# A change to a kernel

A Trainium2 kernel in Tile. Each change is traced through the code before it is run; then its result is given, and at the end why.

## The inputs

From the reference program:

~~~python
kernel_name = 'mk_cond_resid_d1_seqx_r4_d36b50'
def setup_inputs(seed: int=0):
    np.random.seed(seed)
    _w = jnp.asarray
    def _rec_inputs():
        import jax
        import jax.numpy as jnp
        _rk = jax.random.key(seed)
        x = -0.0005207 + 1.001 * jax.random.normal(jax.random.fold_in(_rk, 1), (8, 512, 256), jnp.float32)
        _lenS = 512 - jax.random.randint(jax.random.fold_in(_rk, 7), (8,), 0, max(1, 512 // 4) + 1, jnp.int32)
        _lenS2 = 512 - jax.random.randint(jax.random.fold_in(_rk, 8), (8,), 0, max(1, 512 // 4) + 1, jnp.int32)
        fside_Bx8_0 = jax.random.uniform(jax.random.fold_in(_rk, 11), (8, 8), jnp.float32, 0.0, 0.556406)
        condB_sharedgateprob = jax.random.uniform(jax.random.fold_in(_rk, 12), (8,), jnp.float32, 0.0, 0.794948)
        return (x, fside_Bx8_0, condB_sharedgateprob)
    x, fside_Bx8_0, condB_sharedgateprob = _rec_inputs()
    def _L0_cond_setup():
        import jax, jax.numpy as jnp
        import numpy as np
        E, B, S, D, F = (8, 2, 256, 256, 1024)
        key = jax.random.key(seed)
        ks = jax.random.split(key, 9)
        sc_d = 1.0 / np.sqrt(D)
        sc_f = 1.0 / np.sqrt(F)
        hidden_states = jax.random.normal(ks[0], (B, S, D), dtype=jnp.float32)
        gating_probs = jax.nn.softmax(jax.random.normal(ks[1], (B, E), dtype=jnp.float32), axis=-1)
        shared_gate_prob = jax.nn.sigmoid(jax.random.normal(ks[2], (B, 1), dtype=jnp.float32))
        Wg = jax.random.normal(ks[3], (E, D, F), dtype=jnp.float32) * sc_d
        Wu = jax.random.normal(ks[4], (E, D, F), dtype=jnp.float32) * sc_d
        Wd = jax.random.normal(ks[5], (E, F, D), dtype=jnp.float32) * sc_f
        Sg = jax.random.normal(ks[6], (D, F), dtype=jnp.float32) * sc_d
        Su = jax.random.normal(ks[7], (D, F), dtype=jnp.float32) * sc_d
        Sd = jax.random.normal(ks[8], (F, D), dtype=jnp.float32) * sc_f
        return {'hidden_states': hidden_states, 'gating_probs': gating_probs, 'shared_gate_prob': shared_gate_prob, 'Wg': Wg, 'Wu': Wu, 'Wd': Wd, 'Sg': Sg, 'Su': Su, 'Sd': Sd}
    _L0_cond_all = _L0_cond_setup()
    _L0_cond_in = {k: v for k, v in _L0_cond_all.items() if k in ('Wg', 'Wu', 'Wd', 'Sg', 'Su', 'Sd')}
    del _L0_cond_all
    return {'x': x, 'fside_Bx8_0': fside_Bx8_0, 'condB_sharedgateprob': condB_sharedgateprob, 'L0_cond_Wg': _L0_cond_in['Wg'], 'L0_cond_Wu': _L0_cond_in['Wu'], 'L0_cond_Wd': _L0_cond_in['Wd'], 'L0_cond_Sg': _L0_cond_in['Sg'], 'L0_cond_Su': _L0_cond_in['Su'], 'L0_cond_Sd': _L0_cond_in['Sd']}
~~~

## The kernel

This version passes the check below. Parts that the changes do not touch are left out, as marked.

~~~python
from contextlib import ExitStack
import concourse.bass as bass
import concourse.tile as tile
from concourse import mybir
from concourse.bass import ts
from concourse.masks import make_identity
from concourse._compat import with_exitstack
F32 = mybir.dt.float32
AF = mybir.ActivationFunctionType
ALU = mybir.AluOpType
PSUM = bass.MemoryType.PSUM
@with_exitstack
def kernel_body(
    ctx: ExitStack,
# ... lines 15 to 25 left out
):
    nc = tc.nc
    B, S, D = x.shape
    E, _, F = Wg.shape
    P = 128
    NT = S // P
    NE = E + 1
    NI = 4
# ... lines 34 to 36 left out
    PAIRS = ((1, 0), (0, 2), (3, 0), (1, 2), (3, 1), (3, 2))
    STARRED = 3
    OCT = (5, 6, 7)
    CO = tuple(c - 0.5 for c in CI)
    THREE = (("p0", "q0", 0, 1), ("p1", "q1", 2, 3), ("p2", "q2", "p3", "q3", 4, 5))
    HOSTS = {
        5: ((1, 0), (1, 1), (2, 0)),
        6: ((2, 1), (3, 0), (3, 1)),
        7: ((4, 0), (4, 1), (8, 0)),
    }
    PASSES = (
        "0a 0b 1a 1b 2a 2b 3a 3b 4a 4b 8a 5a 5b 6a 6b 7a 7b 8b",
        "0a 0b 1a 1b 2a 5a 5b 2b 3a 6a 6b 3b 4a 7a 7b 4b 8a 8b",
    )
    ACROSS = [(i, NI + j) for j in range(NI) for i in range(NI)]
    OWN = (0, 1, 2, 3)
    const = ctx.enter_context(tc.tile_pool(name="const", bufs=1))
    wpool = ctx.enter_context(tc.tile_pool(name="w", bufs=6))
    atpool = ctx.enter_context(tc.tile_pool(name="at", bufs=2))
    upool = ctx.enter_context(tc.tile_pool(name="u", bufs=3))
    xpool = ctx.enter_context(tc.tile_pool(name="xp", bufs=4))
    vpool = ctx.enter_context(tc.tile_pool(name="v", bufs=3))
# ... lines 59 to 67 stand in the diff
    dpool = ctx.enter_context(tc.tile_pool(name="d", bufs=2))
    iopool = ctx.enter_context(tc.tile_pool(name="io", bufs=4))
    dram = ctx.enter_context(
        tc.tile_pool(name="dram", bufs=1, space=bass.MemoryType.DRAM)
    )
    ps_g = ctx.enter_context(tc.tile_pool(name="ps_g", bufs=3, space=PSUM))
    ps_o = ctx.enter_context(tc.tile_pool(name="ps_o", bufs=1, space=PSUM))
    ident = const.tile([P, P], F32, name="ident")
    make_identity(nc, ident)
    gp = nc.gpsimd
    ve = nc.vector
    def weights(e):
        return (Wg[e], Wu[e], Wd[e]) if e < E else (Sg, Su, Sd)
    coef = const.tile([P, NE, B], F32, name="coef")
    NG = B * E + B
    NB = -(-NG // 32)
    gates_in = zpool.tile([P, 4, NB * 32], F32, tag="z", name="gates_in")
    gall = const.tile([P, NB * 32], F32, name="gall")
    gt = gall[:, 0 : B * E].rearrange("p (b e) -> p b e", e=E)
    sgt = gall[:, B * E : NG]
    def load_gates():
        ve.memset(gates_in[:, 0], 0.0)
# ... lines 90 to 103 left out
    def make_coef():
        rest = const.tile([P, B], F32, name="rest")
        gp.tensor_scalar(rest, sgt, -1.0, 1.0, ALU.mult, ALU.add)
        for e in range(E):
            gp.tensor_tensor(coef[:, e, :], gt[:, :, e], rest, ALU.mult)
        gp.tensor_copy(coef[:, E, :], sgt)
# ... lines 110 to 114 left out
    held = [False, False]
# ... lines 116 to 121 left out
        return ps_o.tile([P, S], F32, tag=f"po{k}", name=name), k
# ... lines 123 to 127 left out
    def load_rows(pool, tag, b, first=False):
        rows = []
        for c in range(2):
# ... lines 131 to 136 left out
            rows.append(t)
# ... lines 138 to 142 left out
    def load_turned(to, b):
        at = x[b].rearrange("(c r t) d -> r t c d", r=32, t=NT)
        for k in (1, 0):
            for q in range(4):
                nc.sync.dma_start(
                    to[k][ts(q, 32)].rearrange("r (t c d) -> r t c d", t=NT, d=32),
                    at[:, :, :, ts(4 * k + q, 32)],
                )
    def first_products(u, rows, spare):
        xt = xhub[0, 0] = xpool.tile([P, 2, S], F32, tag="x", name="x0_0")
        banks = []
        for k in range(2):
            pt, n = new_po(f"ptx0_0_{k}")
            turned[n] = True
            banks.append(pt)
# ... lines 158 to 191 left out
                    for t in range(2):
                        nc.tensor.transpose(
                            at[:, 2 * c + t], rows[i][c][:, t, ts(k, P)], ident
                        )
            for n_, k in enumerate((1, 0)):
                pt = banks[k]
                if k == 1:
                    nc.scalar.copy(xt[:, 1], pt)
                else:
                    ve.scalar_tensor_tensor(
                        xt[:, 0], xt[:, 1], -CI[i], pt, ALU.mult, ALU.add
                    )
                if n_ == 1:
                    xhub[h, i] = xt
                yield
    pin = tc.keep_in_program_order
    in_use = [0]
    IO = 4
    def form_tile(name="form", shape=(P, 2, S)):
        in_use[0] += 1
        return iopool.tile(list(shape), F32, tag="io", name=name)
    def drop(n=1):
        in_use[0] -= n
    second_pass = [False]
    ARRIVE, SETTLE, LEAVE = (4, 4), (4, 6), (2, 4)
    def wait(n):
        for _ in range(n[second_pass[0]] if isinstance(n, tuple) else n):
            yield
    def prepare_hubs(h):
        for i in range(NI):
            to = xdram[h, i] = dram.tile([P, 2, S], F32, tag=f"xd{h}_{i}", name=f"xd{h}_{i}")
            rows = [
                zpool.tile([P, S], F32, tag="z", name=f"xin{i}_{k}_{h}") for k in range(2)
            ]
            load_turned(rows, NI * h + i)
            yield from wait(4)
            yield 1
            both = form_tile()
            for k in (1, 0):
                yield "v"
                pin(ve.transpose(both[:, k], rows[k]))
                if k == 0 and CI[i] != 0.0:
                    yield "v"
                    pin(ve.scalar_tensor_tensor(
                        both[:, 0], both[:, 1], -CI[i], both[:, 0], ALU.mult, ALU.add
                    ))
            yield from wait(1)
            for k in (1, 0):
                pin(nc.sync.dma_start(to[:, k], both[:, k]))
            if not OCT:
                made_hubs.append(i)
                drop()
# ... lines 244 to 246 left out
            pin(ve.scalar_tensor_tensor(
# ... lines 248 to 251 left out
            pin(nc.sync.dma_start(xodram[i], both))
            made_hubs.append(i)
            drop()
    def one_op(to, a, b, op):
        if second_pass[0]:
            yield "p"
            gp.tensor_tensor(to, a, b, op)
        else:
            yield "v"
            pin(ve.tensor_tensor(to, a, b, op))
    def differences_of(key, at, pairs):
        for p in pairs:
# ... lines 264 to 266 left out
            to = dram.tile([P, 3, S], F32, tag=name, name=name)
            t = {}
            yield 2
            for n in (i, j):
                t[n] = form_tile()
                pin(nc.sync.dma_start(t[n], at[n]))
            yield from wait(ARRIVE)
            v, B_i, B_j = t[i][:, 0], t[i][:, 1], t[j][:, 1]
            yield from one_op(v, v, t[j][:, 0], ALU.subtract)
            if d != 1.0 and second_pass[0]:
                yield "p"
                gp.tensor_scalar_mul(v, v, 1.0 / d)
            elif d != 1.0:
                yield
                pin(nc.scalar.mul(v, v, 1.0 / d))
            yield from one_op(B_j, v, B_j, ALU.add)
            yield "p"
            gp.tensor_tensor(B_i, v, B_i, ALU.add)
            yield from wait(SETTLE)
            for k, made in enumerate((v, B_j, B_i)):
                pin(nc.sync.dma_start(to[:, k], made))
            scratch[key, p] = to
            yield from wait(LEAVE)
            drop(2)
    def prepare(h, half):
        while len(made_hubs) < NI:
            yield
        yield from differences_of(h, [xdram[h, i] for i in range(NI)], range(half, len(PAIRS), 2))
# ... lines 295 to 297 left out
    def prepare_across(half):
        for n in range(NI, 2 * NI):
            while len(made_hubs) <= n - NI:
# ... lines 301 to 303 left out
            if n not in hubs_of:
                hubs_of[n] = [form_tile(), False]
                pin(nc.sync.dma_start(hubs_of[n][0], xodram[n - NI]))
                yield from wait(ARRIVE)
                hubs_of[n][1] = True
            hub = hubs_of[n][0]
            while not hubs_of[n][1]:
                yield
            for i in (half, half + 2):
                q = NI * (n - NI) + i
                to = dram.tile([P, 3, S], F32, tag=f"xsX_{q}", name=f"xsX_{q}")
                yield 1
                f = form_tile()
                if n == NI:
                    to_x = xdram[0, i] = dram.tile([P, 2, S], F32, tag=f"xd0_{i}", name=f"xd0_{i}")
                    pin(nc.sync.dma_start(to_x, xhub[0, i]))
                yield "v"
                pin(ve.tensor_sub(f[:, 0], xhub[0, i][:, 0], hub[:, 0]))
                yield
                pin(nc.scalar.mul(f[:, 0], f[:, 0], 1.0 / (CI[i] - CO[n - NI])))
                yield "v"
                pin(ve.tensor_add(f[:, 1], f[:, 0], hub[:, 1]))
                pin(nc.sync.dma_start(to[:, 0], f[:, 0]))
                yield from wait(LEAVE)
                pin(nc.sync.dma_start(to[:, 1], f[:, 1]))
                yield from wait(1)
                yield "p"
                gp.tensor_tensor(f[:, 0], f[:, 0], xhub[0, i][:, 1], ALU.add)
                yield from wait(SETTLE)
                pin(nc.sync.dma_start(to[:, 2], f[:, 0]))
                scratch["X", q] = to
                drop()
                yield
            drop(hubs_of[n].count(None))
            hubs_of[n].append(None)
    def row_across(u, n):
        yield 2
        halves = [form_tile() for _ in range(2)]
        for k in range(NI):
            pin(nc.sync.dma_start(halves[k // 2][:, k % 2], u.oct["h", n, NI + k]))
        yield from wait(ARRIVE)
        for t in halves:
            yield "p"
            gp.tensor_tensor(t[:, 0], t[:, 0], t[:, 1], ALU.add)
        yield "p"
        to = halves[0][:, 0]
        gp.tensor_tensor(to, to, halves[1][:, 0], ALU.add)
        yield from wait(SETTLE)
        pin(nc.sync.dma_start(kept_tile(u, ("rows", n), [P, S]), to))
        yield from wait(LEAVE)
        drop(2)
    def difference_across(u, p):
        i, j = PAIRS[p]
        both = {}
        yield 2
        for n in (j, i):
            both[n] = form_tile()
            pin(nc.sync.dma_start(both[n], u.oct["P", NI + n]))
        yield from wait(ARRIVE)
        for m in range(2):
            yield "p"
            gp.tensor_tensor(both[j][:, m], both[j][:, m], both[i][:, m], ALU.subtract)
        yield from wait(SETTLE)
        pin(nc.sync.dma_start(kept_tile(u, ("f", p), [P, 2, S]), both[j]))
        yield from wait(LEAVE)
        drop(2)
    def load_x(h, i):
        xhub[h, i] = xpool.tile([P, 2, S], F32, tag="x", name=f"x{h}_{i}")
        nc.sync.dma_start(xhub[h, i], xdram[h, i])
    def x_difference(u, p):
        i, j = u.pairs[p]
        v = vpool.tile([P, S], F32, tag="v", name=f"v{u.name}_{p}")
        if (u.forms, p) not in scratch:
            assert u.kind not in ("X", "Z")
            d = CI[i] - CI[j]
            made = ve.tensor_sub(v, xhub[u.h, i][:, 0], xhub[u.h, j][:, 0])
            if p >= 2:
                tc.keep_in_program_order(made)
            elif d != 1.0:
                nc.scalar.mul(v, v, 1.0 / d)
        else:
            nc.sync.dma_start(v, scratch[u.forms, p][:, 0])
        u.V[p] = v
    def x_scaled(u, p):
        i, j = PAIRS[p]
        if CI[i] - CI[j] != 1.0:
            nc.scalar.mul(u.V[p], u.V[p], 1.0 / (CI[i] - CI[j]))
    def x_first_sum(u, p):
        b = u.VB[p] = bpool.tile([P, 2, S], F32, tag="b", name=f"b{u.name}_{p}")
        made = (gp if p == 4 else ve).tensor_tensor(
            b[:, 0], u.V[p], xhub[u.h, PAIRS[p][1]][:, 1], ALU.add
        )
        if p not in (0, 4):
            tc.keep_in_program_order(made)
    def x_sums(u, p):
        i, j = u.pairs[p]
        v = u.V[p]
        if (u.forms, p) not in scratch:
            if p not in u.VB:
                x_first_sum(u, p)
            b = u.VB[p]
            made = (gp if p < 5 else ve).tensor_tensor(
# ... lines 406 to 412 left out
            u.store.append((scratch[u.h, p], v, b))
# ... lines 414 to 416 left out
    def store_forms(u):
        for to, v, b in u.store:
            nc.sync.dma_start(to[:, 0], v)
            nc.sync.dma_start(to[:, 1:3], b)
# ... lines 421 to 435 left out
    class Unit:
        pass
    units = []
    for h in range(NH):
        for k, place in enumerate(PASSES[h].split()):
            e, g = int(place[0]), "ab".index(place[1])
# ... lines 442 to 447 left out
            u.Ps, u.Ds, u.f, u.bank, u.h_ = {}, {}, {}, {}, {}
            u.sg, u.rows, u.cols, u.X, u.store = {}, {}, {}, {}, []
# ... lines 450 to 453 left out
            u.C, u.pairs, u.forms = CI, PAIRS, h
            if u.kind == "X":
                u.C, u.pairs, u.forms = CI + CO, ACROSS, "X"
            elif u.kind == "Z":
                u.C, u.forms = CO, "Z"
            u.ca, u.opened, u.xo, u.P_, u.a2 = {}, {}, {}, {}, None
            units.append(u)
    octets = {}
    for u in units:
        u.nxt = next((v for v in units[u.n + 1 :] if v.kind != "L"), None)
        u.guest, u.seat = None, None
        u.roomy = u.kind == "N" and u.n + 3 < len(units) and u.nxt.kind != "Z"
# ... lines 466 to 468 left out
    for e, hosts in HOSTS.items():
        for k, (items, host) in enumerate(zip(THREE, hosts)):
            u = at_unit[(NH - 1,) + host]
            u.guest, u.seat, u.items = at_unit[NH - 1, e, 0], k, items
# ... lines 473 to 475 left out
    def remember(u, what, t, part=None, shape=None):
        if u.h or u.closes and what[0] not in ("w", "f"):
# ... lines 478 to 484 left out
        pin(nc.sync.dma_start(cache[key] if part is None else cache[key][:, part], t))
    def recall(u, what, t, part=None):
        at = cache[(u.e, u.g) + what]
        nc.sync.dma_start(t, at if part is None else at[:, part])
    def kept_tile(u, what, shape):
        if what not in u.oct:
            name = f"oct{u.e}_" + "_".join(str(k) for k in what)
            u.oct[what] = dram.tile(shape, F32, tag=name, name=name)
        return u.oct[what]
    def store_half(u, what, m, t):
        nc.sync.dma_start(kept_tile(u, what, [P, 2, S])[:, m], t)
    def store_feature(u, i, j, t):
        nc.sync.dma_start(kept_tile(u, ("h", i, j), [P, S]), t)
# ... lines 498 to 514 left out
    def scaled_d(u):
        u.a2 = dpool.tile([P, NI, P], F32, tag="a2", name=f"a2{u.name}", bufs=1)
        return nc.scalar.mul(u.a2, u.raw_d[:, :, 0:P], 2.0)
    def make_at(u, i):
        a, A = u.raw[i][:, :, 0], u.raw[i][:, :, 1]
        u.at[i] = A
        if u.C[i] == 0.0 or known(u, ("w", i)):
            return
        if u.C[i] % 1.0 and i not in u.ca:
            pin(scaled_w(u, i))
        if i in u.ca:
            gp.tensor_tensor(A, u.ca[i], A, ALU.add)
        else:
            at_of(A, u.C[i], a, A)
    def at_of(t, c, a, A):
        if c == -1.0:
            gp.tensor_tensor(t, A, a, ALU.subtract)
        else:
            gp.tensor_tensor(t, a, A, ALU.add)
            if c == 2.0:
                gp.tensor_tensor(t, t, a, ALU.add)
    def w_difference(u, p):
        i, j = u.pairs[p]
# ... lines 538 to 540 left out
        else:
            gp.tensor_tensor(U, u.at[i], u.at[j], ALU.subtract)
        u.U[p] = U
    def w_scaled(u, p):
        i, j = u.pairs[p]
        d = u.C[i] - u.C[j]
        W = bpool.tile([P, 2, 2, P], F32, tag="wb", name=f"wb{u.name}_{p}")
# ... lines 548 to 557 left out
    def w_combined(u, p):
# ... lines 559 to 562 left out
        gp.tensor_tensor(W[:, 0], u.U[p], a[0], ALU.subtract)
        gp.tensor_tensor(W[:, 1], a[1], u.U[p], ALU.subtract)
# ... lines 565 to 578 left out
    def make_ad(u):
        a, A = u.raw_d[:, :, 0:P], u.raw_d[:, :, P : 2 * P]
        t = A[:, 1:NI]
        if u.nxt is None:
            t = dpool.tile([P, NI - 1, P], F32, tag="a2", name=f"ad{u.name}", bufs=1)
        if u.n == 0:
            u.a2 = dpool.tile([P, NI, P], F32, tag="a2", name=f"a2{u.name}", bufs=1)
        have = u.nxt is not None and known(u, ("wd",))
        for i in range(NI):
            u.ad[i] = A[:, i]
            if CI[i] != 0.0 and not have:
                u.ad[i] = t[:, i - 1]
                if CI[i] == 2.0 and u.a2 is not None and u.n:
                    gp.tensor_tensor(u.ad[i], u.a2[:, i], A[:, i], ALU.add)
                else:
                    at_of(u.ad[i], CI[i], a[:, i], A[:, i])
        if u.n == 0:
            nc.scalar.mul(u.a2, a, 2.0)
    def d_forms(u, p):
        i, j = PAIRS[p]
        lo, hi = min(i, j), max(i, j)
        both = u.dforms[p] = upool.tile([P, 3, P], F32, tag="ud", name=f"ud{u.name}_{p}", bufs=5)
        U, W = both[:, 0], both[:, 1:3]
        u.Ud[p] = U
        u.Wd[p] = {lo: W[:, 0], hi: W[:, 1]}
        if known(u, ("d", p)):
            recall(u, ("d", p), both)
            return
        gp.tensor_tensor(U, u.ad[i], u.ad[j], ALU.subtract)
        at, d = U.unsqueeze(1).to_broadcast([P, 2, P]), CI[i] - CI[j]
        for c, a in ((2.0, u.a2), (1.0, u.raw_d)):
            while a is not None and d >= c:
                gp.tensor_tensor(W, at, a[:, lo : hi + 1 : hi - lo, 0:P], ALU.subtract)
# ... lines 612 to 618 stand in the diff
    def new_bank(u, m, name, spare=False):
        if spare and u.n == 0:
            turned[m] = False
            return ps_o.tile([P, S], F32, tag=f"po{m}", name=f"{name}{m}_{u.name}")
        return ps_g.tile([P, S], F32, tag=f"g{m}", name=f"{name}{m}_{u.name}")
    def finish(u, m, i, j, bank):
        if m == 0:
            s = spool.tile([P, S], F32, tag="sg", name=f"sg{i}{j}_{u.name}")
            nc.scalar.activation(s, bank, AF.Silu)
            u.sg[i, j] = s
        else:
            b = j if u.kind == "X" else NI * u.h + j
            t = hpool.tile([P, S], F32, tag="h", name=f"h{i}{j}_{u.name}")
            ve.scalar_tensor_tensor(
                t, u.sg[i, j], coef[:, u.e, b : b + 1], bank, ALU.mult, ALU.mult
            )
            if u.kind != "X":
                u.h_[i, j] = t
            elif i >= NI > j:
                u.h_[i - NI, j] = t
            else:
                store_feature(u, i, j, t)
                u.h_["far", i, j] = t
    def P_step(u, i, m):
# ... lines 643 to 652 left out
        if u.kind == "A":
            if i == 3:
                t = hpool.tile([P, S], F32, tag="h", name=f"P{i}{m}_{u.name}")
# ... lines 656 to 713 left out
        u.xo[n] = iopool.tile([P, 2, S], F32, tag="io", name=f"xo{u.name}_{n}")
# ... lines 715 to 718 left out
    def seed(u, p, ms=(0, 1)):
        i, j = u.pairs[p]
# ... lines 721 to 723 left out
    def R1_step(u, p, m):
        i, j = u.pairs[p]
        bank = u.bank[j, i, m]
        nc.tensor.matmul(
            bank, u.U[p][:, m], u.V[p], start=False, stop=True, skip_group_check=True
        )
        if (u.n, p, m) != (0, 5, 1):
            open_other(u, p, m)
    def open_other(u, p, m):
        i, j = u.pairs[p]
        other = new_bank(u, m, f"c{i}{j}")
        made = ve.tensor_sub(other, u.Ds[j, m], u.bank[j, i, m])
        u.bank[i, j, m] = other
        if (u.n, p, m) == (0, 5, 1):
            tc.keep_in_program_order(made)
    def R_step(u, p, m, r):
        i, j = u.pairs[p] if r == 0 else u.pairs[p][::-1]
        bank = u.bank[i, j, m]
        nc.tensor.matmul(
            bank, u.W[p][:, r, m], u.VB[p][:, r],
            start=False, stop=True, skip_group_check=True,
        )
        if r == 1:
            ve.tensor_add(bank, bank, u.Ds[j, m])
# ... lines 748 to 757 stand in the diff
        )
    def h_sums(u, p):
        i, j = u.pairs[p]
        if u.kind == "X":
            at = j - NI, i
            u.sums += [("rows", at[0], at), ("cols", at[1], at), ("far", j, ("far", i, j))]
            return
        if not starred(u, p):
            return
        if u.kind != "Z" or p > 0:
            h_difference(u, p)
        for k, l in ((i, j), (j, i)):
            for which, n in (("rows", k), ("cols", l)):
                u.sums.append((which, n, (k, l)))
    def add_sum(u):
        while u.sums:
            which, n, at = u.sums.pop(0)
            if which == "far":
                if at[1] == 0:
                    continue
                far_sum(u, n, at[1])
                return
            sums = getattr(u, which)
            first = n not in sums
            if first and u.kind == "X" and (which, n) not in u.opened:
                u.opened[which, n] = at
                continue
            if first:
                sums[n] = sumpool.tile(
                    [P, S], F32, tag="sum", name=f"{which}{n}_{u.name}"
                )
            other = u.h_[u.opened.get((which, n), (n, n))] if first else sums[n]
            gp.tensor_tensor(sums[n], other, u.h_[at], ALU.add)
            return
    def far_sum(u, n, i):
        if i == 1:
            if n % 2 == 0:
                u.far = form_tile(f"far{n}_{u.name}")
            u.fars[n] = u.far[:, n % 2]
# ... lines 797 to 803 stand in the diff
            add_sum(u)
    def starred(u, p):
        return u.n + 1 < len(units) or p < STARRED
    def closes(u, p):
        return ending(u) and starred(u, p) or u.n + 2 == len(units) and p >= STARRED
    def ending(u):
        return u.closes and u.h + 1 == NH
    kept = {}
    def keep(u, acc, *keys):
        for key in keys:
            if key in acc:
                kept[key] = dram.tile(
                    [P, S], F32, tag=f"kept{key[0]}{key[1]}", name=f"kept{key[0]}{key[1]}"
                )
                nc.sync.dma_start(kept[key], acc[key])
    DOWN_ACROSS = ("p0", 0, "p1", 1, 3, "p2", 2, 4, 5, "p3", "q0", "q1", "q2", "q3")
    def guest_loads(L, items):
        for what in items:
            if isinstance(what, str):
                which, n = "rows" if what[0] == "p" else "cols", int(what[1])
                getattr(L, which)[n] = load_kept(L, (which, n), sumpool, "sum")
                if n not in L.piece:
                    t = L.piece[n] = atpool.tile([P, D], F32, tag="at", name=f"wd{n}_{L.name}")
                    nc.sync.dma_start(t, cache[L.e, L.g, "wd"][:, n])
                    L.ad[n] = t[:, P : 2 * P]
                if what[0] == "p":
                    continue
            else:
                i, j = PAIRS[what]
                L.h_[i, j] = load_kept(L, ("h", i, NI + j), hpool, "h")
                L.h_[j, i] = load_kept(L, ("h", j, NI + i), dpool, "a2", 1)
                d_forms(L, what)
            yield
    def load_kept(u, what, pool, tag, bufs=None):
        t = pool.tile([P, S], F32, tag=tag, name="_".join(map(str, what)) + u.name, bufs=bufs)
        nc.sync.dma_start(t, u.oct[what])
        return t
    def look_ahead(u, items):
        if u.kind != "X":
            return
        for k, what in enumerate(items):
            if isinstance(what, int) and k < 2 and what not in u.X:
                if k == 0 or PAIRS[what] in u.h_ and PAIRS[what][::-1] in u.h_:
                    h_difference(u, what)
    def down(u, acc):
# ... lines 849 to 888 left out
            po, k = new_po(f"{key[0]}{key[1]}_{u.name}")
            turned[k] = False
            nc.tensor.matmul(po, w, b, start=True, stop=True)
            return po, k
        late = []
        def close_late(one=False):
            while late:
                p, i, d = late.pop(0)
                V = acc["V", p]
                if abs(d) == 1.0:
                    gp.tensor_tensor(
                        acc["b", i], acc["b", i], V, ALU.add if d > 0 else ALU.subtract
                    )
                else:
                    put(("b", i), V, 1.0 / d, True)
                    if one:
                        break
        def pair(p):
            i, j = PAIRS[p]
            d = CI[i] - CI[j]
            A, k = single(("r", p), u.Wd[p][i], u.h_[i, j])
            put(("B", j), A, 1.0)
# ... lines 911 to 918 stand in the diff
            else:
                if p in OWN:
                    o, full = seeded(("S", p), *args)
                    if not full:
                        ve.tensor_add(o, o, acc["S", p])
                else:
                    o, _ = single(("s", p), *args)
                put(("B", i), o, -1.0)
                put(("V", p), o, -1.0)
            yield
            nc.tensor.matmul(
                A, u.Ud[p], u.X[p], start=False, stop=True, skip_group_check=True
            )
            put(("V", p), A, 1.0)
            if closes(u, p):
                late.extend(((p, i, d), (p, j, -d)))
            held[k] = False
            po_next[0] = 1 - k
            if opened:
                keep(u, acc, ("V", p), ("S", p))
            yield
        if u.kind == "X":
            order = DOWN_ACROSS
        elif u.kind == "L":
            order = tuple(what for items in THREE for what in items)
        elif u.kind == "A":
            order = (0, 1, 2, 3, "p0", "q0", 4, 5, "q1", "p1", "q2", "p2", "q3", "p3")
        elif u.n + 1 < len(units):
            order = (0, 1, 2, 3, 4, "p0", "q0", 5, "q1", "p1", "q2", "p2", "q3", "p3")
        else:
            order = (0, 1, 2, "q1", "q2", "p1", "q0", "p2", "p0", "q3", "p3")
        if u.kind != "L":
            remember(u, ("wd",), u.raw_d)
        done = {}
# ... lines 953 to 958 stand in the diff
            if what[0] == "p":
                close_late()
            if what[0] == "p":
                flush_sums(u, "rows", i)
                done[what] = carried(
                    ("b", i), u.piece[i][:, 0:P] if u.piece else u.raw_d[:, i, 0:P], u.rows[i]
                )
            else:
                flush_sums(u, "cols", i)
                if u.kind == "L":
                    po = carried(("B", i), u.ad[i], u.cols[i])
                else:
                    po, _ = single(("q", i), u.ad[i], u.cols[i])
                    put(("B", i), po, 1.0)
                done[what] = po
                close_late(True)
            if opened:
                keep(u, acc, ("b" if what[0] == "p" else "B", i))
            if ending(u) and f"p{i}" in done and f"q{i}" in done:
                if CI[i] != 0.0:
                    put(("B", i), acc["b", i], -CI[i])
# ... lines 980 to 982 left out
    def turn_back(h, i, r):
        b = NI * h + i
        block = ends.pop((h, i, r))
# ... lines 986 to 991 left out
    def scaled_add(to, t, s):
        if abs(s) == 1.0:
            yield "p"
            gp.tensor_tensor(to, to, t, ALU.add if s > 0 else ALU.subtract)
        else:
            yield "v"
            pin(ve.scalar_tensor_tensor(to, t, s, to, ALU.mult, ALU.add))
    def close_rows(h, rows):
        for i in rows:
            yield 2
            y = form_tile(f"y{h}_{i}")
            for r in range(2):
                pin(nc.sync.dma_start(y[:, r], kept["bB"[r], i]))
            first = True
            for p, (k, j) in enumerate(PAIRS):
# ... lines 1007 to 1013 left out
                pin(nc.sync.dma_start(vs[:, 0], kept["V", p]))
                if p in OWN:
                    pin(nc.sync.dma_start(vs[:, 1], kept["S", p]))
                yield from wait(ARRIVE)
                if p in OWN:
                    yield "p"
                    gp.tensor_tensor(vs[:, 0], vs[:, 0], vs[:, 1], ALU.subtract)
                    if i == k:
                        yield "p"
                        gp.tensor_tensor(y[:, 1], y[:, 1], vs[:, 1], ALU.subtract)
                yield from scaled_add(y[:, 0], vs[:, 0], s)
                drop()
# ... lines 1026 to 1029 left out
            to = form_tile(f"to{h}_{i}")
            for r in range(2):
                yield "v"
                pin(ve.transpose(to[:, r], y[:, r]))
            drop()
            yield 1
            xr = form_tile(f"xr{h}_{i}", (P, S // 32, 2, 32))
            for q in range(4):
                pin(nc.sync.dma_start(xr[ts(q, 32)], squares(x, NI * h + i, q)))
            yield from wait(ARRIVE)
            for r in range(2):
                yield "p"
                gp.tensor_tensor(
                    xr[:, :, r], to[:, r].rearrange("p (c d) -> p c d", d=32), xr[:, :, r], ALU.add
                )
            drop()
            yield from wait(SETTLE)
            for q in range(4):
                pin(nc.sync.dma_start(squares(out, NI * h + i, q), xr[ts(q, 32)]))
            yield from wait(LEAVE)
            drop()
# ... lines 1051 to 1056 left out
    def add_x(h, i):
        lower, upper = (ends[h, i, r] for r in range(2))
        xt = turned_x.pop(i)
        gp.tensor_tensor(lower, lower, xt[:, 0], ALU.add)
        if CI[i] == 1.0:
            gp.tensor_tensor(lower, lower, xt[:, 1], ALU.add)
        elif CI[i] != 0.0:
            ve.scalar_tensor_tensor(lower, xt[:, 1], CI[i], lower, ALU.mult, ALU.add)
        gp.tensor_tensor(upper, upper, xt[:, 1], ALU.add)
    def cross(u, i, j, r, first):
# ... lines 1067 to 1069 left out
        nc.tensor.matmul(
            cross_banks[r], u.raw_d[:, i, ts(r, P)], u.h_[i, j],
# ... lines 1072 to 1076 left out
    def square_back(h, i):
        to = xpool.tile([P, 2, S], F32, tag="x", name=f"tq{h}_{i}")
        at = out[NI * h + i].rearrange("(c r t) d -> r t c d", r=32, t=NT)
        for r in range(2):
            ve.transpose(to[:, r], ends.pop((h, i, r)))
            for q in range(4):
                (nc.scalar if i and q % 2 else nc.sync).dma_start(
                    at[:, :, :, ts(4 * r + q, 32)],
                    to[ts(q, 32), r].rearrange("r (t c d) -> r t c d", t=NT, d=32),
# ... lines 1086 to 1096 left out
    def tail(u, i, j, first):
        for t in range(NT):
            bank, opens = tail_part(j, t)
            nc.tensor.matmul(
                bank, u.h_[i, j][:, ts(t, P)], u.raw_d[:, i],
# ... lines 1102 to 1115 left out
        for what in "Q00 Q01 P10 P11 P20 P21 Q10 Q11 Q20 Q21 P30 P31 R00 Q30 R01 Q31".split()
    ]
    OPENING_STEPS = HUB_STEPS[:10] + [("P", 3, 0), ("R", 0, 0), ("P", 3, 1), ("R", 0, 1)]
    def prepare_next(u, p):
        nxt = u.nxt
        if nxt.kind == "X":
# ... lines 1122 to 1138 left out
        elif p >= 2:
            load_w(nxt, p - 2)
            if p < 5 and u.kind != "Z":
                make_at(nxt, p - 2)
            elif u.kind == "Z" and p > 2:
# ... lines 1144 to 1147 left out
    def end_next(u, p):
        nxt = u.nxt
        if nxt.kind == "X":
# ... lines 1151 to 1155 left out
    def first_step(u, m):
        nxt = u.nxt
        if nxt.kind == "X":
# ... lines 1159 to 1161 left out
        elif nxt.kind == "Z":
# ... lines 1163 to 1172 left out
    def across(u):
# ... lines 1174 to 1176 left out
        last = len(u.pairs) - 1
# ... lines 1178 to 1183 left out
        for q, (i, n) in enumerate(u.pairs):
# ... lines 1185 to 1187 left out
            if q + 3 <= last:
# ... lines 1189 to 1193 left out
            if last - 5 < q < last:
                load_x(u.h, q - last + 4)
            if q >= last - 3:
                prepare_next(u, q - last + 5)
            if q < last:
# ... lines 1199 to 1203 left out
            for m in range(2):
                if q < last:
# ... lines 1206 to 1209 left out
                for r in (1, 0):
                    if (m, r) == (0, 1) and 0 < q < last:
# ... lines 1212 to 1215 left out
                    if (m, r) == (0, 0) and q < last:
                        w_combined(u, q + 1)
                    R_step(u, q, m, r)
                    if q == last and m == 1 and r == 0:
                        last_scaled(u)
                    for _ in range(min(len(pending), 2 if (i, m, r) in TWO_AT else 1)):
                        hub_f(u, *pending.pop(0))
                    if m == 1 and r == 0:
                        h_sums(u, q)
                        if q + 2 <= last:
# ... lines 1226 to 1248 left out
    def load_diagonal(u):
        for n in range(NI):
            u.h_[n, n] = load_kept(u, ("h", NI + n, NI + n), hpool, "h")
# ... lines 1252 to 1261 left out
    def gate_up(u):
        nxt = u.nxt
# ... lines 1264 to 1278 left out
        if u.kind == "Z":
# ... lines 1280 to 1286 left out
        for kind, i, m in () if u.kind == "Z" else HUB_STEPS if u.n else OPENING_STEPS:
# ... lines 1288 to 1315 left out
        for p in range(len(PAIRS)):
            last = p + 1 == len(PAIRS)
# ... lines 1318 to 1324 left out
            if nxt is not None and nxt.kind == "X" and p == 5:
                w_combined(nxt, 0)
            if nxt is not None:
                if u.kind == "Z":
# ... lines 1329 to 1331 left out
                for k in FORMS.get(u.forms_at, FORMS[None]).get(p, ()) if u.n and u.kind != "Z" else ():
                    d_forms(u, k)
            if not last and u.n:
# ... lines 1335 to 1337 left out
            for m in range(2):
                stepped = True
                if not last:
# ... lines 1341 to 1350 left out
                for r in range(2):
# ... lines 1352 to 1354 left out
                    if u.kind == "Z" and p == 1 and (m, r) == (1, 0):
                        h_difference(u, 0)
# ... lines 1357 to 1383 left out
                    if last and m == 1 and r == 1 and nxt is not None:
                        if u.kind == "Z":
# ... lines 1386 to 1401 left out
    ORDERS = {
        "X": 'GDGGDGGDGGDGDGDGDGGDGDGGGGGGGGGGGGGGGGGGGGGGGGGDGGGGGGGGGGGGGGGGGGGGGGDGGDGGDGGGDGGGGGGGGGGGGGGGGGGGGGDGGDGGDGGGGDGGDGGDGGGGDGGGGGGGG',
        "Z": 'GGGDGGDGGDGGDGGDGGDGDGGDGGDGGDGGDGGDGGDGDGGDGGDGGDGGDGGDGD',
    }
    MORE = {"A": 2, ("A", "after X"): 5, ("N", "after X"): 3, ("N", "after"): 3, ("N", "second"): 3}
    def spread(tokens, start, total):
        out, room, k = {}, sum(t in "DE" for t in tokens), 0
        for t in tokens:
            k += t in "DE"
            at = start + (total - start) * k / room
            out.setdefault(min(total, int(at) if at == int(at) else int(at) + 1), []).append(t)
        return out
    def order_of(u, place, left):
        if u.nxt is None:
            return LAST
        if u.n == 0:
            return FIRST
        if u.kind in "XZ":
            return ORDERS[u.kind]
        more = MORE.get((u.kind, place), MORE.get(u.kind, 0))
        if not more and not u.guest and u.nxt.kind != "Z":
            return ORDER
        hub = {2 * k: ["D"] for k in range(1, 9)}
# ... lines 1425 to 1431 stand in the diff
            for k, some in enumerate(groups):
                tokens += "L" * (k + 1 == len(groups)) + "DDD" * (k > 0) + some
            tokens += "D" * (18 + more - tokens.count("D"))
        total = 50 if u.nxt.kind == "Z" else 52
        rest = spread(tokens, 16, total)
        line = ""
        for g in range(1, total + 1):
            line += "G" + "".join(hub.get(g, [])) + "".join(rest.get(g, []))
        return line
    def take_of(order, left, least):
        done, nG = 0, 0
        for k, what in enumerate(order):
            if what == "G":
                if nG >= least and done >= left:
                    break
                nG += 1
            done += what == "D"
        return nG, order[k:].count("D")
    FIRST = "TGGTGGTGG" + "G" * 16 + BLOCK * 5
    LAST = (
        HUB + BLOCK * 4 + "GDGDGDGDGDGD" + "GDGDAAZBGBGGYGYYYZBXBX" + "XXSS"
# ... lines 1453 to 1468 left out
    by_hand.enter_context(
        tc.manual_schedule(engines=HAND | {mybir.EngineType.Activation})
    )
    loaded = [load_rows(hpool, "h", 0, True)]
    load_rest(loaded[0], 0)
    load_w(units[0], 0, (nc.scalar, nc.sync))
    load_gates()
    spare = touch_banks()
    for i in range(1, NI):
        loaded.append(load_rows(hpool, "h", i))
        load_w(units[0], i)
    turning = turn_x(0, loaded)
    first_products(units[0], loaded[0], spare)
    for m in range(2):
        P_step(units[0], 0, m)
    load_d(units[0])
    make_coef()
    for i in range(NI):
        make_at(units[0], i)
    behind, acc = iter(()), {}
    aheads = [[prepare_hubs(1)], []]
    for half in range(2):
        if OCT:
            aheads[half].append(prepare_across(half))
        aheads[half].append(prepare(1, half))
    wanted, queue = [None, None], []
    ALL = tuple(range(1, 106))
    SLOTS = {
        "pass 0": {"v": (21, 33, 45, 57, 70, 82, 89, 101), "p": (33, 40, 53, 65, 80, 101)},
        "A": {"v": (19, 33, 37, 65, 77, 84, 101), "p": (4, 33, 40, 48, 53, 60, 68, 80, 88)},
        "pass 1": {"v": (33, 37, 41, 53, 65, 77, 89, 101), "p": tuple(range(21, 95))},
    }
    BEFORE_Z = 70
    FLUSH = 36
    def step_ahead(u, slot, key):
        taken = set()
        if u.nxt is not None and u.nxt.kind == "Z" and key > BEFORE_Z:
            return
        for k, lane in enumerate(aheads):
            what = wanted[k]
            if key % 2 == 0 and u.n < 18 and what not in ("v", "p"):
                continue
            if isinstance(what, int):
                if u.nxt and u.nxt.kind == "X" and slot > 4 or in_use[0] + what > IO:
                    continue
            elif what and (what in taken or key not in SLOTS[u.slots][what]):
                continue
            taken.add(what)
            while lane or queue:
                if not lane:
                    lane.append(queue.pop(0))
                try:
                    wanted[k] = next(lane[0])
                    break
                except StopIteration:
                    lane.pop(0)
                    wanted[k] = None
    prior, left = None, 0
    for u in units:
        if u.kind == "L":
            continue
        second_pass[0] = u.n > 18
        final = u.closes
        nxt = u.nxt
        if prior is None:
            place = None
        elif prior.kind in "XZ":
            place = "after X" if prior.kind == "X" else "after"
        else:
            place = {"after": "second", "second": "third"}.get(place)
        u.forms_at = "late" if place in ("after", "second") else "guest" if u.guest else None
        if place == "third" and not u.guest:
            u.forms_at = "third"
        u.slots = "A" if u.kind == "A" else "pass 0" if u.n < 19 else "pass 1"
        g = (across if u.kind == "X" else gate_up)(u)
        nG = nD = 0
        order = order_of(u, place, left)
        take, own = take_of(order, left, {"X": 20, "Z": 21}.get(u.kind, TAKE))
        left = 26 - own
        chores, nC = {}, 0
        if u.kind == "Z":
            next(g)
            chores = inner_chores(u)
        elif u.guest:
            arriving = guest_loads(u.guest, u.items)
            if u.seat == 0:
                visiting = down(u.guest, acc)
        for what in order:
            if what == "G":
                if nG == take:
                    for _ in behind:
                        pass
                    if u.opens:
                        acc = {}
                    behind = down(u, acc)
                if final and nxt is not None and nG in (18, 21, 24, 27):
                    load_x(u.h + 1, (nG - 18) // 3)
                if nxt is None and nG == FLUSH:
                    for lane in aheads + [queue]:
                        for some in lane:
                            for _ in some:
                                pass
# ... lines 1571 to 1576 left out
                        both = iopool.tile([P, NT, D], F32, tag="io", name=f"xin{b}")
# ... lines 1578 to 1580 left out
                if nG > (17 if u.kind == "Z" else min(take, TAKE) if u.n else take + 6) and nG % 2 == 0 or nxt is None:
# ... lines 1582 to 1589 left out
                spent[0] += 1
# ... lines 1591 to 1596 left out
            elif what == "B":
                turn_back(u.h, *ENDS.pop(0))
            elif what == "X":
                i, j, pools = TAILS.pop(0)
# ... lines 1601 to 1603 left out
            elif what == "Y":
                cross(u, *CROSS.pop(0))
            elif what == "A":
                add_x(u.h, ADDED.pop(0))
            elif what == "Z":
                square_back(u.h, SQUARES.pop(0))
            elif what == "S":
                store_rows(STORES.pop(0))
            else:
# ... lines 1613 to 1618 left out
                if what == "L":
# ... lines 1620 to 1625 left out
        for _ in g:
            pass
        prior = u
        if u.kind == "X":
            far = next(v for v in units if v.kind == "Z" and v.e == u.e)
            queue += [row_across(far, n) for n in range(NI)]
            if u.e == OCT[0]:
                queue += [differences_of("Z", xodram, (p,)) for p in range(len(PAIRS))]
# ... lines 1634 to 1636 left out
        if u.n == 0:
            by_hand.close()
            by_hand.enter_context(tc.manual_schedule(engines=HAND))
        for _ in turning:
            pass
# ... lines 1642 to 1654 left out
def kernel(**inputs):
# ... lines 1656 to 1662 left out
    for name in _INS:
        a = _np.ascontiguousarray(inputs[name])
        arrays[f"in_{name}_dram"] = a
        args.append(nc.dram_tensor(f"in_{name}_dram", a.shape, _mybir.dt.from_np(a.dtype), kind="ExternalInput").ap())
    for i, (shape, dtype) in enumerate(_OUTS):
        dt = _mybir.dt.from_np(_np.dtype(dtype))
        args.append(nc.dram_tensor(f"out_{i}_dram", shape, dt, kind="ExternalOutput").ap())
# ... lines 1670 to 1674 left out
~~~

## The check

Each version is built for the chip and then run in the instruction-level simulator with its race detector on. The run must end, and the outputs must be finite and agree with the reference within bounds. A version can fail by a data race, a semaphore race, a deadlock, NaN or inf, wrong values, a read of memory that it has not written, or a refusal by the build. The simulator fills memory that was never written with NaN and refuses most reads of bytes that still belong to an earlier tile. Tile gives a tile its slot at its first write; tiles of one tag take their slots in the order in which the code first writes them, while other ready work may be reordered; a deadlock over slots is found when the kernel is built.

## Change 1, to the kernel above

~~~diff
--- before.py
+++ after.py
@@ -59,9 +59,9 @@
     bpool = ctx.enter_context(tc.tile_pool(name="b", bufs=2))
     ppool = ctx.enter_context(tc.tile_pool(name="p", bufs=6))
     ddpool = ctx.enter_context(tc.tile_pool(name="dd", bufs=8))
-    hpool = ctx.enter_context(tc.tile_pool(name="h", bufs=10))
+    hpool = ctx.enter_context(tc.tile_pool(name="h", bufs=9))
     sumpool = ctx.enter_context(tc.tile_pool(name="sum", bufs=8))
-    tpool = ctx.enter_context(tc.tile_pool(name="t", bufs=2))
+    tpool = ctx.enter_context(tc.tile_pool(name="t", bufs=3))
     apool = ctx.enter_context(tc.tile_pool(name="ap", bufs=1))
     zpool = ctx.enter_context(tc.tile_pool(name="z", bufs=6))
     spool = ctx.enter_context(tc.tile_pool(name="s", bufs=3))
@@ -612,7 +612,10 @@
                 at, d = W, d - c
         u.unsaved.append((spent[0] + 12, p))
     spent = [0]
+    later = []
     def save_forms(u):
+        while later and later[0][0] <= spent[0]:
+            pin(nc.sync.dma_start(*later.pop(0)[1:]))
         while u.unsaved and u.unsaved[0][0] <= spent[0]:
             p = u.unsaved.pop(0)[1]
             remember(u, ("d", p), u.dforms[p])
@@ -748,10 +751,6 @@
         finish(u, m, i, j, bank)
     def h_difference(u, p):
         i, j = PAIRS[p]
-        if u.kind == "L":
-            u.X[p] = u.h_[i, j]
-            gp.tensor_tensor(u.X[p], u.h_[j, i], u.h_[i, j], ALU.subtract)
-            return
         u.X[p] = tpool.tile([P, S], F32, tag="t", name=f"X{p}_{u.name}")
         (gp if known(u, ("d", 0)) and u.roomy else ve).tensor_tensor(
             u.X[p], u.h_[j, i], u.h_[i, j], ALU.subtract
@@ -797,7 +796,7 @@
         to = u.fars[n]
         gp.tensor_tensor(to, u.h_["far", 0, n] if i == 1 else to, u.h_["far", i, n], ALU.add)
         if i == NI - 1:
-            nc.sync.dma_start(kept_tile(u, ("cols", n - NI), [P, S]), to)
+            later.append((spent[0] + 10, kept_tile(u, ("cols", n - NI), [P, S]), to))
             drop(n % 2)
     def flush_sums(u, which, n):
         while any(w == which and k == n for w, k, _ in u.sums):
@@ -911,8 +910,6 @@
             held[k] = True
             close_late()
             yield
-            if u.kind == "L":
-                h_difference(u, p)
             args = u.Wd[p][j], u.h_[j, i]
             if p in OWN and not closes(u, p):
                 carried(("S", p), *args)
@@ -953,6 +950,9 @@
         for k, what in enumerate(order):
             look_ahead(u, order[k : k + 3])
             if isinstance(what, int):
+                if u.kind == "L":
+                    h_difference(u, what)
+                    yield
                 yield from pair(what)
                 continue
             i = int(what[1])
@@ -1425,7 +1425,7 @@
         tokens = "D" * (18 + more)
         if u.guest:
             pairs = sum(isinstance(what, int) for what in u.items)
-            groups = ["EE"] * ((len(u.items) - pairs) // 2) + ["EEE"] * pairs
+            groups = ["EE"] * ((len(u.items) - pairs) // 2) + ["EEEE"] * pairs
             for at, _ in zip((8, 12) if len(groups) == 3 else (8, 10, 12), groups[:-1]):
                 hub[at].append("L")
             tokens = "D" * (left - 5 if place == "after" else max(3, left - 8))
~~~

### Trace

1. Hunks in order.
 - `hpool` goes from 10 to 9 slots (tag "h") and `tpool` from 2 to 3 (tag "t").
 - A list `later` is added, and `save_forms` issues its due stores.
 - `h_difference` loses its L branch, so L writes a "t" tile.
 - `far_sum` queues its store of the far tile (tag "io") instead of issuing it, and `drop` stays in place.
 - `pair` loses its L call to `h_difference`.
 - The loop of `down` gains that call and a `yield`.
 - `order_of` gives a pair item "EEEE" instead of "EEE".

2. Space. S is 512, so a `[P, S]` F32 tile is 2048 bytes per partition. The printed "h" and "t" tiles all have that shape, so one slot less and one more cancel. Growth is zero on the printed lines.

3. L's operands. `u.X[p] = tpool.tile([P, S], F32, tag="t", ...)` is now written from `u.h_[j, i]` and `u.h_[i, j]`. These come from `load_kept` into "a2" and "h", both in SBUF. The engine expression is `(gp if known(u, ("d", 0)) and u.roomy else ve)`. `roomy` requires `u.kind == "N"`, so it is False for L and VectorE runs the subtraction. Two SBUF F32 inputs that both start at partition 0 and an SBUF output are legal there. The quadrant warning for unlike start partitions does not apply.

4. Does the old order matter, now that the difference is formed before `single(("r", p), u.Wd[p][i], u.h_[i, j])`? The old form overwrote `h_[i, j]` in place, so it had to follow that matmul. The new form writes a separate tile and both sources stay intact. `args = u.Wd[p][j], u.h_[j, i]` also reads an unchanged source. The final matmul `A, u.Ud[p], u.X[p]` reads the new tile. The value is the same: h[j,i] − h[i,j].

5. Is `h_[i, j]` loaded before the earlier read? `guest_loads` creates both loads and then `d_forms(L, what)` before its `yield`. The difference sits in `down(L)`, driven by the E tokens. In `order_of`, `hub[at].append("L")` puts the first groups' loads early, and the last group's "L" stands in front of that group's tokens.
 With THREE[0] = ("p0","q0",0,1), the pairs count 2 and the groups are ["EE","EEEE","EEEE"]. The "L" lines up by group, not by item: the loader yields once per q item and once per pair, so three yields serve three groups. Had E tokens run ahead, `u.h_[j, i]` would be a missing key at build.

6. Count the E steps. The printed part of `pair` has `yield` after `close_late()`, after the `else` block, and at the end, three in all. The added `yield` after `h_difference` makes four per pair, and "EEE" becomes "EEEE". For THREE[2], with four strings and two pairs, the groups are EE, EE, EEEE, EEEE. One visit of `down(L)` resumes in the same place at the next seat. The token count agrees with the generator as far as lines 1613 to 1625, left out, can be judged.

7. "t" slots. For an ordinary unit `h_difference` makes one tile per starred pair, and 2 slots carried this before. An L pair interleaved with a host pair holds one extra tile from its difference to its `Ud` matmul. L's next difference comes only after its previous pair has ended, since `yield from pair(what)` returns first. L therefore holds at most one tile, and the added third slot matches. If a host tile has to wait for L's slot, the freeing matmul is at most four E steps away. The host lines are partly left out.

8. "h" slots with 9. The start needs `load_rows(hpool, "h", ...)` for 4 batches times 2, which is 8 tiles and fits. For a guest, `L.h_[i, j]` is now last read by the "r" matmul, the seeded or single products not using it, and by the difference. It was formerly held to the `Ud` matmul as X. The guest's hold thus shortens, which fits one slot less there. Unit X holds far tiles `u.h_["far", i, n]` and others; its peak depends on omitted lines of `across` and `down`, so 9 is not proven there.

9. The deferred store. `later.append((spent[0] + 10, kept_tile(...), to))` evaluates `kept_tile` at once, so `u.oct` has the entry. `save_forms` pops when `later[0][0] <= spent[0]`; due times grow with `spent`, so the head is always the earliest. The tuple slice `[1:]` gives (destination, source) for `dma_start`, the right order.
 For n = 5 and 7 the far tile holds both halves n%2 = 0 and 1. Far tiles arise at n = 4 and 6, and each half is stored once. The half is not rewritten after `i == NI - 1`.

10. Is the `cols` DRAM tile written before it is read? One reader shown is `guest_loads` of `("cols", n)`, in the hosts of pass 1: 1a, 1b, 2a for expert 5, 2b, 3a, 3b for expert 6, and 4a, 4b, 8a for expert 7. The OCT places of pass 0 end at 7b, followed by 8b and then 0a onwards. Ten `spent` steps are far fewer than a unit's roughly 52 G steps, provided `save_forms` is called in each unit; its call is left out. Any such call flushes `later`, as the list is shared and not per unit. The store then precedes the load in program order, and Tile orders a DRAM tile's write and read.

11. The accounting of "io". `drop(n % 2)` runs at n = 5 and n = 7 while the last store is up to 10 steps away. `in_use` then undercounts by one, with IO = 4 slots. Could a lane take a fifth tile? `step_ahead` tests `in_use[0] + what > IO`; two lanes of `row_across` at 2 each reach 4 and pass that test. A pinned sync load of the fifth tile ahead of the pinned store on the same queue would wait for a slot that only that store frees: a deadlock found at the build.
 It needs the second lane to start within those steps while the first holds its tiles. `queue += [row_across...]` comes only after X's unit has ended. For n = 5 there may be no lane work left by then. For n = 7 the last sum follows `h_sums(u, 15)` at the end of `across`. In the next unit, for experts 5 and 6, `u.nxt.kind == "X" and slot > 4` blocks most requests. After 7b the unit 8b has no such block. The timing lines are left out, so this stays possible, not shown.

12. Weighing. Values, operands, token counts and DRAM order hold on the printed lines. The open faults are a build deadlock over "io" slots through the early `drop`, then one over "h" with 9 slots. No printed line forces either. The riskiest new access is the late read of the far tile by the queued store. Its data is held by Tile's release rule, which waits for every accessor. The forecast is a pass, with deadlock as the main alternative.

Verdict before the run: it passes the check (chance of passing: 62 in 100).

### Result

The version deadlocked.

~~~text
DeadlockException: Deadlock detected!
Tile form_10540 (needed by I-10543, InstDMACopy from kernel.py::343) is waiting for a slot of tag 'io' of pool 'io' (bufs=4); all of that tag's slots are held by far6_0_7_1_10189, form_10512, form_10513, form_10539.
Tile h_0_51_5_0_12109 (needed by I-12110, InstDMACopy from kernel.py::838) is waiting for a slot of tag 'a2' of pool 'd' (bufs=1); all of that tag's slots are held by a20_8_1_10465.
Tile xr1_0_18264 (needed by I-18265, InstDMACopy from kernel.py::1055) is waiting for a slot of tag 'x' of pool 'xp' (bufs=4); all of that tag's slots are held by x1_0_10672, x1_1_10689, x1_2_10725, x1_3_10749.
Tile u0_8_1_3_10658 (needed by I-10659, InstTensorTensor from kernel.py::542) is waiting for a slot of tag 'u' of pool 'u' (bufs=3); all of that tag's slots are held by u0_8_1_0_10470, u0_8_1_1_10475, u0_8_1_2_10481.
Tile v1_0_0_0_11019 (needed by I-11020, InstDMACopy from kernel.py::385) is waiting for a slot of tag 'v' of pool 'v' (bufs=3); all of that tag's slots are held by v0_8_1_3_10656, v0_8_1_4_10708, v0_8_1_5_10770.
Tile S1_0_8_1_10845 (needed by I-10846, InstTensorCopy from kernel.py::875) is waiting for a slot of tag 'po0' of pool 'ps_o' (bufs=1); all of that tag's slots are held by r0_0_8_1_10762.
Tile wb0_8_1_3_10759 (needed by I-10760, InstActivation from kernel.py::555) is waiting for a slot of tag 'wb' of pool 'b' (bufs=2); all of that tag's slots are held by wb0_8_1_0_10472, wb0_8_1_2_10699.
Tile b0_8_1_4_10823 (needed by I-10824, InstDMACopy from kernel.py::416) is waiting for a slot of tag 'b' of pool 'b' (bufs=2); all of that tag's slots are held by b0_8_1_2_10697, b0_8_1_3_10757.
Tile w1_0_0_3_10955 (needed by I-10956, InstDMACopy from kernel.py::506) is waiting for a slot of tag 'w' of pool 'w' (bufs=6); all of that tag's slots are held by w0_8_1_1_10326, w0_8_1_2_10381, w0_8_1_3_10432, w1_0_0_0_10774, w1_0_0_1_10834, w1_0_0_2_10899.
[cut]
~~~

## Trying a fix

Step 11 found this fault. Line 343 is the load in `row_across`: two calls account for `form_10512`, `form_10513`, `form_10539` and the waiting `form_10540`, while `far6_0_7_1_10189` keeps the fourth of 4 slots. Its store sits in `later`, although `drop(n % 2)` has already run. The drop must accompany that store.

~~~diff
--- before.py
+++ after.py
@@ -616,5 +616,7 @@
     def save_forms(u):
         while later and later[0][0] <= spent[0]:
-            pin(nc.sync.dma_start(*later.pop(0)[1:]))
+            _, freed, to, made = later.pop(0)
+            pin(nc.sync.dma_start(to, made))
+            drop(freed)
         while u.unsaved and u.unsaved[0][0] <= spent[0]:
             p = u.unsaved.pop(0)[1]
@@ -797,6 +799,5 @@
         gp.tensor_tensor(to, u.h_["far", 0, n] if i == 1 else to, u.h_["far", i, n], ALU.add)
         if i == NI - 1:
-            later.append((spent[0] + 10, kept_tile(u, ("cols", n - NI), [P, S]), to))
-            drop(n % 2)
+            later.append((spent[0] + 10, n % 2, kept_tile(u, ("cols", n - NI), [P, S]), to))
     def flush_sums(u, which, n):
         while any(w == which and k == n for w, k, _ in u.sums):
~~~

With the far tile counted until its last store is issued, a first `row_across` brings `in_use` to 3, and a second is refused because 3 + 2 exceeds `IO`. The store therefore precedes any load that needs its slot. The longer count delays lane work, and a next far tile may start before the last one is stored, since `far_sum` takes its tile without a test. The 9 "h" slots remain unproven. A pass is more likely than not. Chance of passing: 66 in 100.

The patched version gave wrong values.

~~~text
output 0 (8, 512, 256): relative error 2.037e-01 (under 2e-2 is asked for); farthest at (6, 185, 31): -4.117108345031738 for -0.33197838068008423
~~~

### A second try, on top of the first

The slot deadlock is gone, so its cause was right; the patch likely fell short in what it did to the lanes. The delayed `drop` keeps `in_use` high, and `step_ahead` then refuses lane requests later than before. Lane timing chooses values' paths: when `(u.forms, p)` is not yet in `scratch`, `x_difference` subtracts `xhub` tiles and, for `p >= 2`, leaves the division to `x_scaled`, whose calls are not printed and likely serve the first unit only. Batch 6 is hub 2 of pass 1, which pairs 3 and 5 touch; this fits but does not prove it. The message shows one element only. A repair must restore the original count at `far_sum`, yet issue the queued store before another "io" tile is taken. `form_tile` and the printed `u.xo[n]` tile are those places.

~~~diff
--- before.py
+++ after.py
@@ -208,5 +208,9 @@
     in_use = [0]
     IO = 4
+    def store_later():
+        while later:
+            pin(nc.sync.dma_start(*later.pop(0)[1:]))
     def form_tile(name="form", shape=(P, 2, S)):
+        store_later()
         in_use[0] += 1
         return iopool.tile(list(shape), F32, tag="io", name=name)
@@ -616,7 +620,5 @@
     def save_forms(u):
         while later and later[0][0] <= spent[0]:
-            _, freed, to, made = later.pop(0)
-            pin(nc.sync.dma_start(to, made))
-            drop(freed)
+            pin(nc.sync.dma_start(*later.pop(0)[1:]))
         while u.unsaved and u.unsaved[0][0] <= spent[0]:
             p = u.unsaved.pop(0)[1]
@@ -717,4 +719,5 @@
         store_half(u, ("D", n), m, t)
     def hub_load(u, n):
+        store_later()
         u.xo[n] = iopool.tile([P, 2, S], F32, tag="io", name=f"xo{u.name}_{n}")
         nc.sync.dma_start(u.xo[n], xodram[n - NI])
@@ -799,5 +802,6 @@
         gp.tensor_tensor(to, u.h_["far", 0, n] if i == 1 else to, u.h_["far", i, n], ALU.add)
         if i == NI - 1:
-            later.append((spent[0] + 10, n % 2, kept_tile(u, ("cols", n - NI), [P, S]), to))
+            later.append((spent[0] + 10, kept_tile(u, ("cols", n - NI), [P, S]), to))
+            drop(n % 2)
     def flush_sums(u, which, n):
         while any(w == which and k == n for w, k, _ in u.sums):
~~~

The lanes get back the count of the passing kernel, and every queued far store is pinned ahead of the load that could need its slot, so the first deadlock stays closed. Each such store reads a sum already issued, so no cycle arises there. The value fault closes only if late lane work caused it; a fault in the guest's new difference or its four E steps would remain. The evidence is indirect, so the odds are about even. Chance of passing: 50 in 100.

The patched version passed the check.

The run confirms that the slot cycle is cured with both deferral and early `drop` kept; the patched version was not run on a chip. Why the first try gave wrong values stays a guess at left-out lines. The forecast's "every queued far store" is wider than the patch: the `iopool.tile` named `xin{b}` has no `store_later()` in front of it. Its condition is left out, so whether a store can be queued there is not shown. The first try's "any load that needs its slot" is too wide as well, since `hub_load` takes an "io" tile and loads it without a test of `in_use`. No run tested the `u.xo[n]` hunk alone. `form_tile` may cut the 10-step delay short.

## Why change 1 failed

A count that admits tiles by itself keeps a load from waiting on a later store only if it falls after the last access of the tile it stands for has been issued. If it falls earlier, that access must be issued before any pinned load on the same queue that would wait for a slot that only that access frees. The rule comes from the code, `in_use[0] + what > IO` with pinned DMAs kept in program order. Before the change, `far_sum` issued its store and then ran `drop(n % 2)`, so in the code that store stood in front of every load that the lower count admitted.

The first try moved the `drop` behind the store; the deadlock went, but the values were wrong. The last try put the `drop` back, issued the store before the next `form_tile` or `u.xo[n]` tile, and passed.

The count is therefore more than a guard on slots. It also sets when the lanes advance, and printed lines such as `if (u.forms, p) not in scratch` choose their work by what the lanes have finished. That this choice spoiled the values is likely, not shown.

On a chip. The build stops while the instructions are being ordered, so no program exists and nothing reaches a chip.

The trace in hindsight. Step 11 found the place: early `drop`, `IO` = 4, two `row_across` lanes, and unit 8b without the block. It then closed on "this stays possible, not shown", and step 12 forecast a pass. The printed `queue +=` adds four `row_across` as 7b ends. In 8b `u.nxt.kind == "X"` is false, so of the printed tests on a request for slots, the skip of even `key` values (8b is unit 17) and the `in_use` test, which counts one too few, stand before the two lanes.

Step 12 called the far tile's data safe because Tile's release waits for every accessor. That hold is what keeps the slot from the load in front of the store.

Step 10's "Any such call flushes `later`" is too wide: `save_forms` issues only the entries that are due, so a store can still be queued when the lanes of the next unit start.

Step 11's account of the block itself is right: 6a and 7a stand before the X units 6b and 7b, and 8b does not. Step 8's open doubt is settled by the last run: the patched version keeps the 9 "h" slots and passed. It also keeps the guest's new difference and its four E steps, as steps 4 and 6 judged them.

To carry over. When a store is deferred, check that the count which admits new tiles drops only after that store is issued, or that the store is issued before the next tile is admitted. Otherwise add the held tile to the admitted ones, and see whether a pinned load on the same queue can come before the store. Before moving a drop, check what else the count decides.
